# A change to a kernel

A Trainium2 kernel in Tile for eight cores. Each change is traced through the code before it is run; then its result is given, and at the end why.

## The reference

~~~python
import numpy as np
import jax
import jax.numpy as jnp
def _softmax(x, axis=-1):
    return jax.nn.softmax(x, axis=axis)
def _gelu(x):
    return jax.nn.gelu(x, approximate=True)
def _silu(x):
    return jax.nn.silu(x)
def _sigmoid(x):
    return jax.nn.sigmoid(x)
def _layernorm(x, axis=-1, eps=1e-05):
    m = jnp.mean(x, axis=axis, keepdims=True)
    v = jnp.var(x, axis=axis, keepdims=True)
    return (x - m) / jnp.sqrt(v + eps)
def _scatter_add(tgt, idx, src, axis=0):
    return tgt.at[idx].add(src)
def _segment_sum(src, seg, n):
    return jax.ops.segment_sum(src, seg, n)
kernel_name = 'mk_adj_ffn_d1_adj_r2_8df035'
def setup_float32(seed: int=0):
    np.random.seed(seed)
    _w = jnp.asarray
    def _rec_inputs():
        import jax
        import jax.numpy as jnp
        _gk = jax.random.key(0)
        x = 4.136e-05 + 0.9999 * jax.random.normal(jax.random.fold_in(_gk, 1), (4096, 256), jnp.float32)
        _a = jax.random.bernoulli(jax.random.fold_in(_gk, 2), 0.000488281, (4096, 4096))
        _a = jnp.logical_or(_a, jnp.swapaxes(_a, -1, -2))
        _a = jnp.logical_or(_a, jnp.eye(4096, dtype=bool))
        _af = _a.astype(jnp.float32)
        adj = _af
        return (x, adj)
    x, adj = _rec_inputs()
    def _L0_gnn_setup():
        import jax, jax.numpy as jnp
        import numpy as np
        N = 8192
        D_IN = 256
        D_OUT = 256
        AVG_DEG = 32.0
        key = jax.random.key(0)
        k1, k2, k3, k4 = jax.random.split(key, 4)
        p = AVG_DEG / N
        adjacency = (jax.random.uniform(k1, (N, N)) < p).astype(jnp.float32)
        adjacency = jnp.maximum(adjacency, adjacency.T)
        node_degree = jnp.sum(adjacency, axis=1, keepdims=True) + 1.0
        x = jax.random.normal(k2, (N, D_IN), dtype=jnp.float32)
        W = jax.random.normal(k3, (D_IN, D_OUT), dtype=jnp.float32) * (1.0 / np.sqrt(D_IN))
        b = jax.random.normal(k4, (D_OUT,), dtype=jnp.float32) * 0.01
        return {'x': x, 'adjacency': adjacency, 'node_degree': node_degree, 'W': W, 'b': b}
    _L0_gnn_all = _L0_gnn_setup()
    _L0_gnn_in = {k: v for k, v in _L0_gnn_all.items() if k in ('W', 'b')}
    del _L0_gnn_all
    def _L0_ffn_setup():
        import jax, jax.numpy as jnp
        import numpy as np
        IN_DIM = 256
        HID = 512
        E = 16
        TOPK = 2
        key = jax.random.key(0)
        ks = jax.random.split(key, 8)
        s = 0.02
        x = jax.random.normal(ks[0], (4, 1024, IN_DIM), dtype=jnp.float32)
        Wr = jax.random.normal(ks[1], (IN_DIM, E), dtype=jnp.float32) * s
        br = jnp.zeros((E,), dtype=jnp.float32)
        W1 = jax.random.normal(ks[2], (E, IN_DIM, HID), dtype=jnp.float32) * s
        b1 = jnp.zeros((E, HID), dtype=jnp.float32)
        W2 = jax.random.normal(ks[3], (E, HID, IN_DIM), dtype=jnp.float32) * s
        b2 = jnp.zeros((E, IN_DIM), dtype=jnp.float32)
        return {'x': x, 'Wr': Wr, 'br': br, 'W1': W1, 'b1': b1, 'W2': W2, 'b2': b2}
    _L0_ffn_all = _L0_ffn_setup()
    _L0_ffn_in = {k: v for k, v in _L0_ffn_all.items() if k in ('Wr', 'br', 'W1', 'b1', 'W2', 'b2')}
    del _L0_ffn_all
    return {'x': x, 'adj': adj, 'L0_gnn_W': _L0_gnn_in['W'], 'L0_gnn_b': _L0_gnn_in['b'], 'L0_ffn_Wr': _L0_ffn_in['Wr'], 'L0_ffn_br': _L0_ffn_in['br'], 'L0_ffn_W1': _L0_ffn_in['W1'], 'L0_ffn_b1': _L0_ffn_in['b1'], 'L0_ffn_W2': _L0_ffn_in['W2'], 'L0_ffn_b2': _L0_ffn_in['b2']}
def reference_float32(x, adj, L0_gnn_W, L0_gnn_b, L0_ffn_Wr, L0_ffn_br, L0_ffn_W1, L0_ffn_b1, L0_ffn_W2, L0_ffn_b2):
    import jax
    import jax.numpy as jnp
    def _L0_gnn_ref(x, adjacency, node_degree, W, b):
        import jax, jax.numpy as jnp
        import numpy as np
        N = 8192
        D_IN = 256
        D_OUT = 256
        AVG_DEG = 32.0
        n = adjacency.shape[0]
        a_hat = adjacency + jnp.eye(n, dtype=adjacency.dtype)
        dinv = jax.lax.rsqrt(node_degree)
        a_norm = dinv * a_hat * dinv
        pooled = a_norm @ x + x
        return jax.nn.relu(pooled @ W + b)
    def _L0_ffn_ref(x, Wr, br, W1, b1, W2, b2):
        import jax, jax.numpy as jnp
        import numpy as np
        IN_DIM = 256
        HID = 512
        E = 16
        TOPK = 2
        token_shape = x.shape[:-1]
        xf = x.reshape(-1, x.shape[-1])
        T = xf.shape[0]
        logits = xf @ Wr + br
        probs = jax.nn.softmax(logits, axis=-1)
        topk_w, topk_idx = jax.lax.top_k(probs, TOPK)
        topk_w = topk_w / jnp.maximum(topk_w.sum(-1, keepdims=True), 1e-09)
        combine = jnp.zeros((T, E), dtype=xf.dtype).at[jnp.arange(T)[:, None], topk_idx].add(topk_w)
        y = jnp.zeros_like(xf)
        for e in range(E):
            h = jax.nn.gelu(xf @ W1[e] + b1[e], approximate=False)
            o = h @ W2[e] + b2[e]
            y = y + combine[:, e:e + 1] * o
        y = xf + y
        return y.reshape(*token_shape, IN_DIM)
    deg = jnp.maximum((adj != 0).astype(jnp.float32).sum(-1), 1.0)
    x = x + _L0_gnn_ref(_layernorm(x, axis=-1), adj, deg[..., None], L0_gnn_W, L0_gnn_b)
    x = x + _L0_ffn_ref(_layernorm(x, axis=-1)[None], L0_ffn_Wr, L0_ffn_br, L0_ffn_W1, L0_ffn_b1, L0_ffn_W2, L0_ffn_b2)[0]
    return x
_drawn_inputs = setup_float32
def setup_float32(seed=0):
    import zlib
    import numpy as np
    out = dict(_drawn_inputs(seed))
    spreads = {'L0_ffn_br': (0.0, 0.287), 'L0_ffn_b1': (0.0, 0.8), 'L0_ffn_b2': (0.0, 0.272)}
    factors = {'L0_gnn_b': 8.0}
    for name, (base, spread) in spreads.items():
        noise = np.random.default_rng([zlib.crc32(name.encode()), seed]).standard_normal(out[name].shape)
        drawn = base * np.exp(spread * noise) if base else spread * noise
        out[name] = jnp.asarray(drawn.astype(out[name].dtype))
    for name, factor in factors.items():
        out[name] = (out[name] * factor).astype(out[name].dtype)
    return out
def setup_inputs():
    return {k: jnp.asarray(v).astype(jnp.bfloat16) for k, v in setup_float32(0).items()}
def reference(**inputs):
    out = reference_float32(**{k: v.astype(jnp.float32) for k, v in inputs.items()})
    return jax.tree.map(lambda v: v.astype(jnp.bfloat16), out)
~~~

## The kernel

This version passes the check below.

~~~python
import concourse.bass as bass
import concourse.tile as tile
from concourse import mybir
from concourse.masks import make_identity
from concourse.libnrt import PhysicalAddress, get_dma_mask_from_physical, logical_to_physical_core_id
ALU = mybir.AluOpType
ACTF = mybir.ActivationFunctionType
BF = mybir.dt.bfloat16
FP16 = mybir.dt.float16
F32 = mybir.dt.float32
I32 = mybir.dt.int32
U32 = mybir.dt.uint32
U16 = mybir.dt.uint16
AX = mybir.AxisListType
PSUM = bass.MemoryType.PSUM
RG = [list(range(8))]
def input_shard_spec():
    s = ("core_a", "core_b", "hbm")
    return {"adj": (s, None)}
def kernel(tc, ins, outs):
    nc = tc.nc
    x, adj = ins["x"], ins["adj"]
    W, b = ins["L0_gnn_W"], ins["L0_gnn_b"]
    Wr, br = ins["L0_ffn_Wr"], ins["L0_ffn_br"]
    W1, b1, W2, b2 = ins["L0_ffn_W1"], ins["L0_ffn_b1"], ins["L0_ffn_W2"], ins["L0_ffn_b2"]
    out = outs[0]
    V, S, G, T = nc.vector, nc.scalar, nc.gpsimd, nc.tensor
    pid = nc.partition_id()
    SP = [mybir.EngineType.SP]
    NOV = 15
    with tc.sbuf_pool(name="sb", bufs=1) as sb, tc.tile_pool(name="wk", bufs=2) as wk:
        xo = sb.tile([128, 4, 256], BF, name="xo")
        nc.scalar.dma_start(out=xo[:], in_=x[bass.ds(pid * 512, 512), :].rearrange("(t p) d -> p t d", p=128))
        W1sb = [sb.tile([128, 2, 512], BF, name=f"W1_{e}") for e in range(16)]
        W2sb = [sb.tile([128, 4, 256], BF, name=f"W2_{e}") for e in range(16)]
        Wsb = sb.tile([128, 2, 256], BF, name="Wsb")
        Wrsb = sb.tile([128, 2, 16], BF, name="Wrsb")
        bbc = sb.tile([128, 256], BF, name="bbc")
        brbc = sb.tile([128, 16], BF, name="brbc")
        b1sb = sb.tile([16, 512], BF, name="b1sb")
        b2sb = sb.tile([16, 256], BF, name="b2sb")
        nc.scalar.dma_start(out=Wsb[:], in_=W[:, :].rearrange("(r p) d -> p r d", p=128))
        nc.scalar.dma_start(out=Wrsb[:], in_=Wr[:, :].rearrange("(r p) e -> p r e", p=128))
        nc.scalar.dma_start(out=bbc[:], in_=b[:].partition_broadcast(128))
        nc.scalar.dma_start(out=brbc[:], in_=br[:].partition_broadcast(128))
        nc.scalar.dma_start(out=b1sb[:], in_=b1[:, :])
        nc.scalar.dma_start(out=b2sb[:], in_=b2[:, :])
        ident = sb.tile([128, 128], BF, name="ident")
        make_identity(nc, ident[:])
        ones = sb.tile([128, 128], BF, name="ones")
        V.memset(ones[:], 1.0)
        zeros = sb.tile([128, 512], BF, name="zeros")
        V.memset(zeros[:], 0.0)
        epst = sb.tile([128, 1], F32, name="epst")
        V.memset(epst[:], 1e-5)
        tri = sb.tile([128, 128], BF, name="tri")
        G.affine_select(out=tri[:], in_=ones[:], compare_op=ALU.is_gt, fill=0.0, base=0,
                        pattern=[[1, 128]], channel_multiplier=-1)
        def iota(shape, dt, pattern, base=0, cm=0, nm=""):
            t = sb.tile(shape, dt, name=nm)
            G.iota(t[:], pattern=pattern, base=base, channel_multiplier=cm, allow_small_or_imprecise_dtypes=True)
            return t
        ie16 = iota([128, 16], U32, [[1, 16]], nm="ie16")
        it64 = iota([128, 64], FP16, [[1, 64]], base=1, nm="it64")
        itov = iota([128, NOV * 64], FP16, [[1, NOV * 64]], base=1, nm="itov")
        it512 = iota([128, 512], FP16, [[1, 512]], nm="it512")
        ipart = iota([128, 1], F32, [[0, 1]], cm=1, nm="ipart")
        thr = iota([128, 7], F32, [[64, 7]], base=64, nm="thr")
        kk = iota([128, 16], F32, [[1, 16]], nm="kk")
        vals = sb.tile([128, 4, 5], BF, name="vals")
        G.iota(vals[:, :, 0:1], pattern=[[0, 4], [0, 1]], base=0, channel_multiplier=1, allow_small_or_imprecise_dtypes=True)
        G.iota(vals[:, :, 1:2], pattern=[[128, 4], [0, 1]], base=0, channel_multiplier=0, allow_small_or_imprecise_dtypes=True)
        ess = sb.tile([128, 8], F32, name="ess")
        G.iota(ess[0:64, :], pattern=[[2, 8]], base=0, channel_multiplier=0, allow_small_or_imprecise_dtypes=True)
        G.iota(ess[64:128, :], pattern=[[2, 8]], base=1, channel_multiplier=0, allow_small_or_imprecise_dtypes=True)
        xno = sb.tile([128, 4, 256], BF, name="xno")
        h2a = sb.tile([128, 4, 256], BF, name="h2a")
        xb = sb.tile([128, 4, 256], F32, name="xb")
        zb = sb.tile([128, 4, 256], F32, name="zb")
        dinv = sb.tile([128, 4], F32, name="dinv")
        Ma = sb.tile([128, 4, 16], BF, name="Ma")
        oh = sb.tile([128, 4, 2, 16], BF, name="oh")
        lg = sb.tile([128, 4, 16], F32, name="lg")
        mx = sb.tile([128, 4, 8], F32, name="mx")
        R1 = sb.tile([128, 4, 16], FP16, name="R1")
        Pst = sb.tile([128, 4, 1024], BF, name="Pst")
        b1T = sb.tile([128, 4, 16], F32, name="b1T")
        cbT = sb.tile([16, 4, 128], BF, name="cbT")
        def ln_coef(mv, n, nm):
            sd = wk.tile([128, n], F32, name="sd" + nm)
            rs = wk.tile([128, n], F32, name="rs" + nm, bufs=4)
            nmr = wk.tile([128, n], F32, name="nmr" + nm, bufs=4)
            S.activation(sd[:], mv[:, :, 1], ACTF.Sqrt, bias=epst[:], scale=1.0)
            V.reciprocal(rs[:], sd[:])
            V.scalar_tensor_tensor(nmr[:], mv[:, :, 0], -1.0, rs[:], op0=ALU.mult, op1=ALU.mult)
            return rs, nmr
        with tc.tile_pool(name="pp", bufs=1, space=PSUM) as pp:
          with tc.tile_pool(name="fr", bufs=1) as fr:
            xr = fr.tile([128, 32, 256], BF, name="xr")
            xn = fr.tile([128, 32, 256], BF, name="xn")
            AT = [fr.tile([128, 32, 128], BF, name=f"AT{i}") for i in range(4)]
            def ldx(c):
                nc.sync.dma_start(out=xr[:, c * 4:(c + 1) * 4, :],
                                  in_=x[c * 512:(c + 1) * 512, :].rearrange("(t p) d -> p t d", p=128))
            def ldA(it, c):
                nc.sync.dma_start_transpose(out=AT[it][:, c * 16:(c + 1) * 16, :],
                                            in_=adj[it * 128:(it + 1) * 128, c * 2048:(c + 1) * 2048])
            for c in range(4):
                ldx(c)
            ldA(0, 0)
            ldx(4)
            ldx(5)
            ldA(1, 0)
            ldx(6)
            ldx(7)
            ldA(2, 0)
            ldA(3, 0)
            for it in range(4):
                ldA(it, 1)
            for e in range(16):
                nc.sync.dma_start(out=W1sb[e][:], in_=W1[e, :, :].rearrange("(r p) h -> p r h", p=128))
                nc.sync.dma_start(out=W2sb[e][:], in_=W2[e, :, :].rearrange("(r p) h -> p r h", p=128))
            degp = pp.tile([128, 4], F32, name="x")
            T.matmul(degp[:], zeros[:, 0:128], zeros[:, 0:4], start=True, stop=False, skip_group_check=True)
            wu = pp.tile([128, 512], F32, name="tp")
            for c in range(4):
                for k in range(4):
                    T.matmul(wu[:], zeros[:, 0:128], xr[:, c * 4:c * 4 + 2, :].rearrange("p t d -> p (t d)"), start=True, stop=True)
            def ln1(src, dst, n, stats, engs):
                mv = wk.tile([128, n, 2], F32, name="mv", bufs=4)
                for k in range(n):
                    if stats[k] == "S":
                        jk = wk.tile([128, 256], BF, name="jk")
                        e2 = wk.tile([128, 2], F32, name="e2")
                        S.activation(jk[:], src[:, k, :], ACTF.Square, scale=0.0625, accum_out=e2[:, 0:1])
                        S.activation(jk[:], src[:, k, :], ACTF.Identity, scale=1.0 / 256, accum_out=mv[:, k, 0:1])
                        V.tensor_tensor(e2[:, 1:2], mv[:, k, 0:1], mv[:, k, 0:1], op=ALU.mult)
                        V.tensor_tensor(mv[:, k, 1:2], e2[:, 0:1], e2[:, 1:2], op=ALU.subtract)
                        continue
                    st = wk.tile([128, 6], F32, name="st", bufs=4)
                    V.bn_stats(st[:], src[:, k, :])
                    V.bn_aggr(mv[:, k, :], st[:])
                rs, nmr = ln_coef(mv, n, "a")
                for k in range(n):
                    if engs[k] == "S":
                        S.activation(dst[:, k, :], src[:, k, :], ACTF.Identity, bias=nmr[:, k:k + 1], scale=rs[:, k:k + 1])
                    elif engs[k] == "G":
                        G.tensor_scalar(dst[:, k, :], src[:, k, :], rs[:, k:k + 1], nmr[:, k:k + 1], op0=ALU.mult, op1=ALU.add)
                    else:
                        V.tensor_scalar(dst[:, k, :], src[:, k, :], rs[:, k:k + 1], nmr[:, k:k + 1], op0=ALU.mult, op1=ALU.add)
            ln1(xo, xno, 4, "VVVV", "VVSS")
            for c in range(8):
                ln1(xr[:, c * 4:(c + 1) * 4, :], xn[:, c * 4:(c + 1) * 4, :], 4, "SVVV", "SGGV")
            def pre(it):
                xoT = pp.tile([128, 2, 128], BF, name="sm", bufs=2)
                for d in range(2):
                    T.transpose(xoT[:, d, :], xno[:, it, d * 128:(d + 1) * 128], ident[:])
                xoTs = wk.tile([128, 2, 128], BF, name="xoTs")
                S.copy(xoTs[:], xoT[:])
                zw = pp.tile([128, 256], F32, name="zp", bufs=2)
                for d in range(2):
                    T.matmul(zw[:], xoTs[:, d, :], Wsb[:, d, :], start=d == 0, stop=d == 1)
                V.tensor_tensor(zb[:, it, :], zw[:], bbc[:], op=ALU.add)
            plt = [pp.tile([128, 2, 2, 128], F32, name="pl", bufs=2) for _ in range(2)]
            for i in range(2):
                T.matmul(plt[i][:].rearrange("p a b c -> p (a b c)"), zeros[:, 0:128], zeros[:], start=True, stop=False,
                         skip_group_check=True)
            def agg(it, c):
                pl = plt[it // 2][:, it % 2, :, :]
                nz = fr.tile([128, 16, 128], BF, name="nz", bufs=2)
                V.tensor_scalar(nz[:], AT[it][:, c * 16:(c + 1) * 16, :], 0.0, None, op0=ALU.not_equal)
                for k in range(16):
                    jt = c * 16 + k
                    for d in range(2):
                        T.matmul(pl[:, d, :], xn[:, jt, d * 128:(d + 1) * 128], AT[it][:, jt, :], start=False,
                                 stop=c == 1 and k == 15, skip_group_check=True)
                    T.matmul(degp[:, it:it + 1], nz[:, k, :], ones[:, 0:1], start=False, stop=c == 1 and k == 15,
                             skip_group_check=True)
                if c == 0:
                    for d in range(2):
                        T.matmul(pl[:, d, :], xno[:, it, d * 128:(d + 1) * 128], ident[:], start=False, stop=False,
                                 skip_group_check=True)
                return pl
            def post(it, pl):
                plT = wk.tile([128, 2, 128], BF, name="plT")
                S.copy(plT[:], pl[:])
                zp = pp.tile([128, 256], F32, name="zp", bufs=2)
                for d in range(2):
                    T.matmul(zp[:], plT[:, d, :], Wsb[:, d, :], start=d == 0, stop=d == 1)
                dg = wk.tile([128, 1], F32, name="dg")
                V.tensor_scalar(dg[:], degp[:, it:it + 1], 1.0, None, op0=ALU.max)
                V.reciprocal(dinv[:, it:it + 1], dg[:])
                z = wk.tile([128, 256], F32, name="z")
                V.scalar_tensor_tensor(z[:], zp[:], dinv[:, it:it + 1], zb[:, it, :], op0=ALU.mult, op1=ALU.add)
                x1 = wk.tile([128, 256], F32, name="x1")
                V.scalar_tensor_tensor(x1[:], z[:], 0.0, xo[:, it, :], op0=ALU.max, op1=ALU.add)
                st = wk.tile([128, 6], F32, name="st", bufs=4)
                V.bn_stats(st[:], x1[:])
                mv = wk.tile([128, 1, 2], F32, name="mvb")
                V.bn_aggr(mv[:, 0, :], st[:])
                h2 = h2a[:, it, :]
                sd = wk.tile([128, 1], F32, name="sdb")
                S.activation(sd[:], mv[:, :, 1], ACTF.Sqrt, bias=epst[:], scale=1.0)
                if it == 3:
                    rs = wk.tile([128, 1], F32, name="rsb")
                    V.reciprocal(rs[:], sd[:])
                    V.tensor_scalar(h2, x1[:], mv[:, 0, 0:1], rs[:], op0=ALU.subtract, op1=ALU.mult)
                else:
                    rs = wk.tile([128, 1], F32, name="rsb")
                    nm = wk.tile([128, 1], F32, name="nmrb")
                    V.reciprocal(rs[:], sd[:])
                    V.scalar_tensor_tensor(nm[:], mv[:, :, 0], -1.0, rs[:], op0=ALU.mult, op1=ALU.mult)
                    S.activation(h2, x1[:], ACTF.Identity, bias=nm[:], scale=rs[:])
                G.tensor_tensor(xb[:, it, :], x1[:], h2, op=ALU.add)
                tp = pp.tile([128, 2, 128], BF, name="sm", bufs=2)
                for r in range(2):
                    T.transpose(tp[:, r, :], h2[:, r * 128:(r + 1) * 128], ident[:])
                h2T = wk.tile([128, 2, 128], BF, name="h2T")
                S.copy(h2T[:], tp[:])
                lp = pp.tile([128, 16], F32, name="sm", bufs=2)
                for r in range(2):
                    T.matmul(lp[:], h2T[:, r, :], Wrsb[:, r, :], start=r == 0, stop=r == 1)
                V.tensor_tensor(lg[:, it, :], lp[:], brbc[:], op=ALU.add)
                V.max(mx[:, it, :], lg[:, it, :])
                mi = wk.tile([128, 8], U32, name="mi")
                V.max_index(mi[:], mx[:, it, :], lg[:, it, :])
                V.tensor_tensor(oh[:, it, :, :], ie16[:].unsqueeze(1).to_broadcast([128, 2, 16]),
                                mi[:, 0:2].unsqueeze(2).to_broadcast([128, 2, 16]), op=ALU.is_equal)
                rk = pp.tile([128, 16], F32, name="tp")
                for c in range(2):
                    T.matmul(rk[:], tri[:], oh[:, it, c, :], start=c == 0, stop=it == 0 and c == 1)
                for j in range(it):
                    for c in range(2):
                        T.matmul(rk[:], ones[:], oh[:, j, c, :], start=False, stop=j == it - 1 and c == 1)
                V.tensor_tensor(Ma[:, it, :], oh[:, it, 0, :], oh[:, it, 1, :], op=ALU.add)
                V.scalar_tensor_tensor(R1[:, it, :], rk[:], 1.0, Ma[:, it, :], op0=ALU.add, op1=ALU.mult)
                G.tensor_copy(vals[:, it, 2:3], mi[:, 0:1])
            def mkP(it):
                ne = 4 if it == 3 else 8
                for e in range(0, 16, ne):
                    V.tensor_tensor(Pst[:, it, e * 64:(e + ne) * 64].rearrange("p (e s) -> p e s", e=ne),
                                    it64[:].unsqueeze(1).to_broadcast([128, ne, 64]),
                                    R1[:, it, e:e + ne].unsqueeze(2).to_broadcast([128, ne, 64]), op=ALU.is_equal)
            bt = pp.tile([128, 4, 16], BF, name="tp")
            for m in range(4):
                T.transpose(bt[:, m, :], b1sb[:, m * 128:(m + 1) * 128], ident[0:16, 0:16])
            S.copy(b1T[:], bt[:])
            for it in range(4):
                pre(it)
            for it in range(4):
                agg(it, 0)
            for it in range(4):
                post(it, agg(it, 1))
            for it in range(4):
                mkP(it)
          with tc.tile_pool(name="stg", bufs=1, reuse_waits="tile") as sg:
            Pov = sg.tile([128, 4, NOV * 64], BF, name="Pov")
            Wk = [(sg.tile([128, 2, 512], BF, name=f"w1k{k}"), sg.tile([128, 4, 256], BF, name=f"w2k{k}")) for k in range(11)] \
                + [(W1sb[k], W2sb[k]) for k in range(NOV - 11)]
            tiles = [(W1sb[e], W2sb[e]) for e in range(16)] + Wk
            every = [sg.tile([128, 7, 512], BF, name=f"every{h}") for h in range(2)]
            for h in range(2):
                G.memset(every[h][:], 0.0)
            acc = [pp.tile([128, 2, 256], F32, name="pl", bufs=2) for i in range(2)]
            for i in range(2):
                T.matmul(acc[i][:].rearrange("p a b -> p (a b)"), zeros[:, 0:128], zeros[:], start=True, stop=False,
                         skip_group_check=True)
            b1k = sb.tile([128, 4, 16], F32, name="b1k")
            def meta(P, ng, ntile, es, nm):
                tw = pp.tile([128, 8, 5], F32, name="tp")
                for g in range(ng):
                    n = min(128, ntile * 64 - g * 128)
                    for it in range(4):
                        T.matmul(tw[0:n, g, :], P[:, it, g * 128:g * 128 + n], vals[:, it, :], start=it == 0, stop=it == 3)
                tws = sb.tile([128, 8, 5], F32, name="tws" + nm)
                if ntile % 2:
                    V.tensor_copy(tws[:, 0:ng - 1, :], tw[:, 0:ng - 1, :])
                    V.tensor_copy(tws[0:64, ng - 1, :], tw[0:64, ng - 1, :])
                    V.memset(tws[64:128, ng - 1, :], 0.0)
                else:
                    V.tensor_copy(tws[:], tw[:])
                tok = sb.tile([128, 8], F32, name="tok" + nm)
                V.tensor_tensor(tok[:], tws[:, :, 0], tws[:, :, 1], op=ALU.add)
                w = sb.tile([128, 8], F32, name="w" + nm)
                V.tensor_tensor(w[:], tws[:, :, 2], es[:], op=ALU.is_equal)
                V.tensor_tensor(w[:], w[:], tws[:, :, 3], op=ALU.mult)
                V.tensor_tensor(w[:], w[:], tws[:, :, 4], op=ALU.add)
                return tok, w
            xg, hpt, hst, ypt, ot, Ct = {}, {}, {}, {}, {}, {}
            NP = 16
            ntl = lambda i: 1 if i == NP - 1 else 2
            meta_r = {}
            def gather(G_, r):
                P, c0 = (Pst, G_ * 256) if G_ < 4 else (Pov, (G_ - 4) * 256)
                n = 192 if G_ == 7 else 256
                if r == 0:
                    xg[G_] = (pp.tile([128, 2, 256], F32, name="x"), wk.tile([128, 2, 256], BF, name="xg"))
                xgp, x_ = xg[G_]
                for it in range(4):
                    T.matmul(xgp[:, r, 0:n], h2a[:, it, r * 128:(r + 1) * 128], P[:, it, c0:c0 + n],
                             start=it == 0, stop=it == 3)
                if r == 1:
                    S.copy(x_[:, 0, 0:n], xgp[:, 0, 0:n])
                    V.tensor_copy(x_[:, 1, 0:n], xgp[:, 1, 0:n])
            def w1(i):
                k = ntl(i)
                hp = pp.tile([128, 4, 2, 64], F32, name="zp", bufs=2)
                x_ = xg[i // 2][1]
                c = (i % 2) * 128
                for t in range(k):
                    for m in range(4):
                        for r in range(2):
                            T.matmul(hp[:, m, t, :], tiles[2 * i + t][0][:, r, m * 128:(m + 1) * 128],
                                     x_[:, r, c + t * 64:c + t * 64 + 64], start=r == 0, stop=r == 1)
                bT = b1T if i < 8 else b1k
                g = i % 8
                hb = wk.tile([128, 4, 2, 64], F32, name="hb")
                V.tensor_tensor(hb[:, :, 0:k, :], hp[:, :, 0:k, :],
                                bT[:, :, g * 2:g * 2 + k].unsqueeze(3).to_broadcast([128, 4, k, 64]), op=ALU.add)
                hs = wk.tile([128, 4, 2, 64], BF, name="hs")
                S.activation(hs[:, :, 0:k, :], hb[:, :, 0:k, :], ACTF.Gelu)
                hst[i] = hs
            def w2m(i):
                k = ntl(i)
                yp = pp.tile([128, 2, 2, 64], F32, name="sm", bufs=2)
                for t in range(k):
                    for r in range(2):
                        for m in range(4):
                            T.matmul(yp[:, r, t, :], tiles[2 * i + t][1][:, m, r * 128:(r + 1) * 128],
                                     hst[i][:, m, t, :], start=m == 0, stop=m == 3)
                yT = wk.tile([128, 2, 128], BF, name="yT")
                if k == 1:
                    V.memset(yT[:, :, 64:128], 0.0)
                S.copy(yT[:, :, 0:k * 64].rearrange("p r (t s) -> p r t s", s=64), yp[:, :, 0:k, :])
                ypt[i] = yT
            def tr(i):
                tp = pp.tile([128, 2, 128], BF, name="tp")
                for r in range(2):
                    T.transpose(tp[:, r, :], ypt[i][:, r, :], ident[:])
                o = wk.tile([128, 256], BF, name="o", bufs=4)
                S.copy(o[:].rearrange("p (r d) -> p r d", r=2), tp[:])
                ot[i] = o
            def mkC(i):
                tok, w = meta_r[i // 8]
                g = i % 8
                C = wk.tile([128, 512], BF, name="C", bufs=3)
                V.tensor_scalar(C[:], it512[:], tok[:, g:g + 1], w[:, g:g + 1], op0=ALU.is_equal, op1=ALU.mult)
                Ct[i] = C
            def comb(i):
                for it in range(4):
                    T.matmul(acc[it // 2][:, it % 2, :], Ct[i][:, it * 128:(it + 1) * 128], ot[i][:], start=False,
                             stop=i == NP - 1 and it % 2 == 1, skip_group_check=True)
            def ldst(ks):
                for k in ks:
                    ekr = nc.values_load(eki[0:1, k:k + 1], engines=SP, min_val=0, max_val=15)
                    nc.sync.dma_start(out=Wk[k][0][:], in_=W1[bass.ds(ekr, 1), :, :].rearrange("a (r p) h -> p (a r) h", p=128))
                    nc.sync.dma_start(out=Wk[k][1][:], in_=W2[bass.ds(ekr, 1), :, :].rearrange("a (r p) h -> p (a r) h", p=128))
            with tc.manual_schedule(engines={mybir.EngineType.PE}):
                cp = pp.tile([128, 16], F32, name="tp")
                for j in range(4):
                    T.matmul(cp[:], ones[:], Ma[:, j, :], start=j == 0, stop=j == 3)
                gather(0, 0)
                gather(0, 1)
                w1(0)
                cmp = wk.tile([128, 16, 7], F32, name="cmp")
                V.tensor_tensor(cmp[:], cp[:].unsqueeze(2).to_broadcast([128, 16, 7]),
                                thr[:].unsqueeze(1).to_broadcast([128, 16, 7]), op=ALU.is_gt)
                nov = sb.tile([128, 16], F32, name="nov")
                V.reduce_sum(nov[:], cmp[:], axis=AX.X)
                inc_ = sb.tile([128, 16], F32, name="inc_")
                z16 = sb.tile([128, 16], F32, name="z16")
                V.memset(z16[:], 0.0)
                V.tensor_tensor_scan(inc_[:], nov[:], z16[:], 0.0, op0=ALU.add, op1=ALU.add)
                ekc = wk.tile([128, 16, 16], F32, name="ekc")
                V.tensor_tensor(ekc[:], inc_[:].unsqueeze(1).to_broadcast([128, 16, 16]),
                                kk[:].unsqueeze(2).to_broadcast([128, 16, 16]), op=ALU.is_le)
                ek = sb.tile([128, 16], F32, name="ek")
                V.reduce_sum(ek[:], ekc[:], axis=AX.X)
                V.tensor_scalar(ek[:], ek[:], 15.0, None, op0=ALU.min)
                eki = sb.tile([128, 16], I32, name="eki")
                V.tensor_copy(eki[:], ek[:])
                obm = sb.tile([128, 16], F32, name="obm")
                V.tensor_tensor(obm[:], inc_[:], nov[:], op=ALU.subtract)
                V.tensor_scalar(obm[:], obm[:], 64.0, -64.0, op0=ALU.mult, op1=ALU.add)
                av = sb.tile([128, 4, 16], F32, name="av")
                V.tensor_tensor(av[:], R1[:], obm[:].unsqueeze(1).to_broadcast([128, 4, 16]), op=ALU.add)
                V.scalar_tensor_tensor(av[:], R1[:], 64.0, av[:], op0=ALU.is_gt, op1=ALU.mult)
                a1 = sb.tile([128, 4, 16], F32, name="a1")
                V.tensor_tensor(a1[:], av[:], oh[:, :, 0, :], op=ALU.mult)
                q = sb.tile([128, 2, 4], F32, name="q")
                V.reduce_sum(q[:, 0, :], a1[:], axis=AX.X)
                qa = sb.tile([128, 4], F32, name="qa")
                V.reduce_sum(qa[:], av[:], axis=AX.X)
                V.tensor_tensor(q[:, 1, :], qa[:], q[:, 0, :], op=ALU.subtract)
                ldst(range(11))
                nlg = sb.tile([128, 4, 16], F32, name="nlg")
                V.tensor_tensor(nlg[:], lg[:], mx[:, :, 0:1].to_broadcast([128, 4, 16]), op=ALU.subtract)
                ex = sb.tile([128, 4, 16], F32, name="ex")
                S.activation(ex[:], nlg[:], ACTF.Exp)
                gl = sb.tile([128, 1], F32, name="gl")
                S.activation(gl[:], ex[:, 0, 0:1], ACTF.Gelu)
                Z = sb.tile([128, 4], F32, name="Z")
                V.reduce_sum(Z[:], ex[:], axis=AX.X)
                sel = sb.tile([128, 4, 16], F32, name="sel")
                V.tensor_tensor(sel[:], ex[:], Ma[:], op=ALU.mult)
                sm = sb.tile([128, 4], F32, name="sm_")
                V.reduce_sum(sm[:], sel[:], axis=AX.X)
                den = sb.tile([128, 4], F32, name="den")
                V.scalar_tensor_tensor(den[:], Z[:], 1e-9, sm[:], op0=ALU.mult, op1=ALU.max)
                rd = sb.tile([128, 4], F32, name="rd")
                V.reciprocal(rd[:], den[:])
                cb = sb.tile([128, 4, 16], BF, name="cb")
                V.tensor_tensor(cb[:], sel[:], rd[:].unsqueeze(2).to_broadcast([128, 4, 16]), op=ALU.mult)
                w2 = sb.tile([128, 4], F32, name="w2")
                V.scalar_tensor_tensor(w2[:], sm[:], -1.0, rd[:], op0=ALU.add, op1=ALU.mult)
                V.tensor_copy(vals[:, :, 4], w2[:])
                V.tensor_tensor(vals[:, :, 3], rd[:], w2[:], op=ALU.subtract)
                for i in range(NP + 1):
                    if i + 1 < NP:
                        w1(i + 1)
                    if 0 < i:
                        tr(i - 1)
                    if i == 2:
                        ldst(range(11, NOV))
                    if i == 3:
                        for it in range(4):
                            T.matmul(acc[it // 2][:, it % 2, :], cbT[:, it, :], b2sb[:], start=False, stop=False,
                                     skip_group_check=True)
                    if i % 2 == 1 and (i + 3) // 2 < 8:
                        gather((i + 3) // 2, 0)
                    if i % 2 == 0 and 1 <= (i + 2) // 2 < 8:
                        if i == 0:
                            gather(1, 0)
                        gather((i + 2) // 2, 1)
                    if i < NP:
                        w2m(i)
                    if i == 0:
                        meta_r[0] = meta(Pst, 8, 16, ess, "s")
                    if i == 0:
                        for it in range(4):
                            P2 = sg.tile([128, NOV * 64], BF, name="P2", bufs=2)
                            V.tensor_scalar(Pov[:, it, :], itov[:], q[:, 0, it:it + 1], None, op0=ALU.is_equal)
                            V.tensor_scalar(P2[:], itov[:], q[:, 1, it:it + 1], None, op0=ALU.is_equal)
                            (V if it % 2 else G).tensor_tensor(Pov[:, it, :], Pov[:, it, :], P2[:], op=ALU.add)
                    if i == 1:
                        ct = pp.tile([16, 4, 128], BF, name="tp")
                        for it in range(4):
                            T.transpose(ct[:, it, :], cb[:, it, :], ident[:])
                        S.copy(cbT[:], ct[:])
                    if i == 5:
                        E = sb.tile([16, 16], BF, name="E")
                        V.tensor_scalar(E[:], ek[0:16, :], ipart[0:16, :], None, op0=ALU.is_equal)
                        bk = pp.tile([128, 4, 16], F32, name="tp")
                        for m in range(4):
                            T.matmul(bk[:, m, :], b1sb[:, m * 128:(m + 1) * 128], E[:], start=True, stop=True)
                        V.tensor_copy(b1k[:], bk[:])
                        eso = sb.tile([128, 8], F32, name="eso")
                        e2 = ek[:].rearrange("p (g t) -> p g t", t=2)
                        V.tensor_copy(eso[0:64, :], e2[0:64, :, 0])
                        V.tensor_copy(eso[64:128, :], e2[64:128, :, 1])
                    if i == 7:
                        meta_r[1] = meta(Pov, 8, NOV, eso, "o")
                    if i < NP:
                        mkC(i)
                    if 0 < i:
                        comb(i - 1)
            res = [sb.tile([128, 2, 256], BF, name=f"res{i}") for i in range(2)]
            for it in range(4):
                V.tensor_tensor(res[it // 2][:, it % 2, :], acc[it // 2][:, it % 2, :], xb[:, it, :], op=ALU.add)
            for h in range(2):
                nc.scalar.dma_start(out=out[h * 256:(h + 1) * 256, :].rearrange("(q p) d -> p q d", p=128), in_=res[h][:])
            with tc.collective(replica_groups=RG, shared_outs=[e_[:] for e_ in every], sems=2) as cc:
                for arm in tc.SwitchCoreId([mybir.EngineType.Pool], n=256):
                    rank = arm.logical % 8
                    first = arm.logical - rank
                    def phys(r):
                        return logical_to_physical_core_id(first + r, arm.node_id_4)
                    if not rank:
                        cc.wait_entry_barrier(synchronizes=[e_[:] for e_ in every])
                    for h in range(2):
                        if rank:
                            dst = PhysicalAddress.from_phys(phys(0), node_id=arm.node_id_4)
                            cc.remote_dma(every[h][:, rank - 1, :], res[h][:].rearrange("p q d -> p (q d)"),
                                          remote_sem=cc.sems[h], pid=dst.pnc, routing_id=dst.rid,
                                          dma_engine_mask=get_dma_mask_from_physical(int(arm) % 128, phys(0)))
                        else:
                            n = sum(bin(get_dma_mask_from_physical(phys(r), int(arm) % 128)).count("1") for r in range(1, 8))
                            cc.wait_inc(cc.sems[h], n, acquire=[every[h][:]])
            for h in range(2):
                with nc.allow_non_contiguous_dma(reason="rows of 512 bytes"):
                    for q in range(2):
                        (nc.sync if h else nc.scalar).dma_start(
                            out=out[512:4096, :].rearrange("(r h q p) d -> h q p r d", r=7, h=2, q=2, p=128)[h, q],
                            in_=every[h][:, :, q * 256:(q + 1) * 256])
~~~

## The check

Each version is built for the chip and then run in the instruction-level simulator with its race detector on. The run must end, and the outputs must be finite and agree with the reference within bounds. A version can fail by a data race, a semaphore race, a deadlock, NaN or inf, wrong values, a read of memory that it has not written, or a refusal by the build. The simulator fills memory that was never written with NaN and refuses most reads of bytes that still belong to an earlier tile. Tile gives a tile its slot at its first write; tiles of one tag take their slots in the order in which the code first writes them, while other ready work may be reordered; a deadlock over slots is found when the kernel is built. The race detector takes semaphore waits and drains, with what follows from them, as order. Queue order serves between TensorE's matmuls and transposes, except in the row-tile case below; on another engine it does not order a compute instruction's write after an earlier compute instruction's read, whatever the distance. It also counts as data races, when nothing orders them, two engines on one PSUM bank and 32-partition quadrant, reads included; two matmuls from different row tiles of one tiling mode into one bank and quadrant; and two Pool instructions in which different Q7 cores both read or both write the same 16 partitions, the cores being counted from each operand's start partition. A wait on an engine's compute instruction covers its earlier compute instructions. Most reads of SBUF or PSUM bytes last written under another tensor's name are refused, padding included.

## Change 1, to the kernel above

~~~diff
--- before.py
+++ after.py
@@ -53,6 +53,8 @@
         V.memset(zeros[:], 0.0)
         epst = sb.tile([128, 1], F32, name="epst")
         V.memset(epst[:], 1e-5)
+        sq0 = sb.tile([128, 1], F32, name="sq0")
+        S.activation(sq0[:], epst[:], ACTF.Sqrt)
         tri = sb.tile([128, 128], BF, name="tri")
         G.affine_select(out=tri[:], in_=ones[:], compare_op=ALU.is_gt, fill=0.0, base=0,
                         pattern=[[1, 128]], channel_multiplier=-1)
@@ -108,12 +110,12 @@
             for c in range(4):
                 ldx(c)
             ldA(0, 0)
+            ldA(1, 0)
             ldx(4)
             ldx(5)
-            ldA(1, 0)
+            ldA(2, 0)
             ldx(6)
             ldx(7)
-            ldA(2, 0)
             ldA(3, 0)
             for it in range(4):
                 ldA(it, 1)
@@ -124,7 +126,7 @@
             T.matmul(degp[:], zeros[:, 0:128], zeros[:, 0:4], start=True, stop=False, skip_group_check=True)
             wu = pp.tile([128, 512], F32, name="tp")
             for c in range(4):
-                for k in range(4):
+                for k in range(4 if c < 3 else 14):
                     T.matmul(wu[:], zeros[:, 0:128], xr[:, c * 4:c * 4 + 2, :].rearrange("p t d -> p (t d)"), start=True, stop=True)
             def ln1(src, dst, n, stats, engs):
                 mv = wk.tile([128, n, 2], F32, name="mv", bufs=4)
@@ -236,7 +238,7 @@
                 V.scalar_tensor_tensor(R1[:, it, :], rk[:], 1.0, Ma[:, it, :], op0=ALU.add, op1=ALU.mult)
                 G.tensor_copy(vals[:, it, 2:3], mi[:, 0:1])
             def mkP(it):
-                ne = 4 if it == 3 else 8
+                ne = 4 if it > 0 else 8
                 for e in range(0, 16, ne):
                     V.tensor_tensor(Pst[:, it, e * 64:(e + ne) * 64].rearrange("p (e s) -> p e s", e=ne),
                                     it64[:].unsqueeze(1).to_broadcast([128, ne, 64]),
@@ -301,7 +303,7 @@
                              start=it == 0, stop=it == 3)
                 if r == 1:
                     S.copy(x_[:, 0, 0:n], xgp[:, 0, 0:n])
-                    V.tensor_copy(x_[:, 1, 0:n], xgp[:, 1, 0:n])
+                    S.copy(x_[:, 1, 0:n], xgp[:, 1, 0:n])
             def w1(i):
                 k = ntl(i)
                 hp = pp.tile([128, 4, 2, 64], F32, name="zp", bufs=2)
@@ -362,6 +364,28 @@
                 gather(0, 0)
                 gather(0, 1)
                 w1(0)
+                nlg = sb.tile([128, 4, 16], F32, name="nlg")
+                V.tensor_tensor(nlg[:], lg[:], mx[:, :, 0:1].to_broadcast([128, 4, 16]), op=ALU.subtract)
+                ex = sb.tile([128, 4, 16], F32, name="ex")
+                S.activation(ex[:], nlg[:], ACTF.Exp)
+                gl = sb.tile([128, 1], F32, name="gl")
+                S.activation(gl[:], ex[:, 0, 0:1], ACTF.Gelu)
+                Z = sb.tile([128, 4], F32, name="Z")
+                V.reduce_sum(Z[:], ex[:], axis=AX.X)
+                sel = sb.tile([128, 4, 16], F32, name="sel")
+                V.tensor_tensor(sel[:], ex[:], Ma[:], op=ALU.mult)
+                sm = sb.tile([128, 4], F32, name="sm_")
+                V.reduce_sum(sm[:], sel[:], axis=AX.X)
+                den = sb.tile([128, 4], F32, name="den")
+                V.scalar_tensor_tensor(den[:], Z[:], 1e-9, sm[:], op0=ALU.mult, op1=ALU.max)
+                rd = sb.tile([128, 4], F32, name="rd")
+                V.reciprocal(rd[:], den[:])
+                cb = sb.tile([128, 4, 16], BF, name="cb")
+                V.tensor_tensor(cb[:], sel[:], rd[:].unsqueeze(2).to_broadcast([128, 4, 16]), op=ALU.mult)
+                w2 = sb.tile([128, 4], F32, name="w2")
+                V.scalar_tensor_tensor(w2[:], sm[:], -1.0, rd[:], op0=ALU.add, op1=ALU.mult)
+                V.tensor_copy(vals[:, :, 4], w2[:])
+                V.tensor_tensor(vals[:, :, 3], rd[:], w2[:], op=ALU.subtract)
                 cmp = wk.tile([128, 16, 7], F32, name="cmp")
                 V.tensor_tensor(cmp[:], cp[:].unsqueeze(2).to_broadcast([128, 16, 7]),
                                 thr[:].unsqueeze(1).to_broadcast([128, 16, 7]), op=ALU.is_gt)
@@ -393,33 +417,27 @@
                 V.reduce_sum(qa[:], av[:], axis=AX.X)
                 V.tensor_tensor(q[:, 1, :], qa[:], q[:, 0, :], op=ALU.subtract)
                 ldst(range(11))
-                nlg = sb.tile([128, 4, 16], F32, name="nlg")
-                V.tensor_tensor(nlg[:], lg[:], mx[:, :, 0:1].to_broadcast([128, 4, 16]), op=ALU.subtract)
-                ex = sb.tile([128, 4, 16], F32, name="ex")
-                S.activation(ex[:], nlg[:], ACTF.Exp)
-                gl = sb.tile([128, 1], F32, name="gl")
-                S.activation(gl[:], ex[:, 0, 0:1], ACTF.Gelu)
-                Z = sb.tile([128, 4], F32, name="Z")
-                V.reduce_sum(Z[:], ex[:], axis=AX.X)
-                sel = sb.tile([128, 4, 16], F32, name="sel")
-                V.tensor_tensor(sel[:], ex[:], Ma[:], op=ALU.mult)
-                sm = sb.tile([128, 4], F32, name="sm_")
-                V.reduce_sum(sm[:], sel[:], axis=AX.X)
-                den = sb.tile([128, 4], F32, name="den")
-                V.scalar_tensor_tensor(den[:], Z[:], 1e-9, sm[:], op0=ALU.mult, op1=ALU.max)
-                rd = sb.tile([128, 4], F32, name="rd")
-                V.reciprocal(rd[:], den[:])
-                cb = sb.tile([128, 4, 16], BF, name="cb")
-                V.tensor_tensor(cb[:], sel[:], rd[:].unsqueeze(2).to_broadcast([128, 4, 16]), op=ALU.mult)
-                w2 = sb.tile([128, 4], F32, name="w2")
-                V.scalar_tensor_tensor(w2[:], sm[:], -1.0, rd[:], op0=ALU.add, op1=ALU.mult)
-                V.tensor_copy(vals[:, :, 4], w2[:])
-                V.tensor_tensor(vals[:, :, 3], rd[:], w2[:], op=ALU.subtract)
                 for i in range(NP + 1):
                     if i + 1 < NP:
                         w1(i + 1)
                     if 0 < i:
                         tr(i - 1)
+                    if i == 2:
+                        ldst(range(11, NOV))
+                    if i == 3:
+                        for it in range(4):
+                            T.matmul(acc[it // 2][:, it % 2, :], cbT[:, it, :], b2sb[:], start=False, stop=False,
+                                     skip_group_check=True)
+                    if i % 2 == 1 and (i + 3) // 2 < 8:
+                        gather((i + 3) // 2, 0)
+                    if i % 2 == 0 and 1 <= (i + 2) // 2 < 8:
+                        if i == 0:
+                            gather(1, 0)
+                        gather((i + 2) // 2, 1)
+                    if i < NP:
+                        w2m(i)
+                    if i == 0:
+                        meta_r[0] = meta(Pst, 8, 16, ess, "s")
                     if i == 2:
                         ldst(range(11, NOV))
                     if i == 3:
@@ -462,6 +480,11 @@
                         meta_r[1] = meta(Pov, 8, NOV, eso, "o")
                     if i < NP:
                         mkC(i)
+                    if i < 4:
+                        P2 = sg.tile([128, NOV * 64], BF, name="P2", bufs=2)
+                        V.tensor_scalar(Pov[:, i, :], itov[:], q[:, 0, i:i + 1], None, op0=ALU.is_equal)
+                        V.tensor_scalar(P2[:], itov[:], q[:, 1, i:i + 1], None, op0=ALU.is_equal)
+                        G.tensor_tensor(Pov[:, i, :], Pov[:, i, :], P2[:], op=ALU.add)
                     if 0 < i:
                         comb(i - 1)
             res = [sb.tile([128, 2, 256], BF, name=f"res{i}") for i in range(2)]
~~~

### Trace

**Step 1. The hunks, in order.**
1. New `sq0` [128,1] in `sb`, written by a ScalarE Sqrt of `epst`.
2. Order of the SP-queue loads `ldA`/`ldx`.
3. Warm-up trips for `c == 3`: 4 becomes 14, into `wu` (PSUM tag `tp`).
4. `mkP`: `ne = 4` for `it > 0`, on `Pst`.
5. `gather`: the second PSUM evacuation moves from V to S.
6. The `nlg` … `vals[:, :, 3]` block moves in front of `cmp`.
7. The main loop gains 16 lines after `tr(i - 1)`: `ldst`, the b2 matmuls, gathers, `w2m`, `meta`. Tags `x`, `xg`, `sm`, `yT`, `tp`, `twss`, `toks`, `ws`, and `acc`.
8. A `Pov`/`P2` build for `i < 4` after `mkC`.

**Step 2. `sq0`.** `S.activation(sq0[:], epst[:], ACTF.Sqrt)` reads `epst`, written two lines earlier by `V.memset(epst[:], 1e-5)`, a tracked dependence. The result is finite and unread. It costs one small tile.

**Step 3. Load order and warm-up.** All `ldx`/`ldA` pairs write disjoint slices of `xr` and `AT`; the set of calls is still 8 `ldx` and 8 `ldA`. Every transpose stays on `nc.sync`, so there is one transposing stream; the Trainium skill's DMA page puts the corruption between different streams. The 10 extra matmuls read `xr[:, 12:14, :]`, loaded by `ldx(3)`, and each has `start=True` on zero weights; nothing reads `wu`.

**Step 4. `mkP`.** With `ne = 4`, `e` is 0, 4, 8, 12, and the slices `e*64:(e+4)*64` cover 0 to 1024 of `Pst[:, it]`. The content is the same.

**Step 5. `S.copy(x_[:, 1, 0:n], xgp[:, 1, 0:n])`.** ScalarE may read PSUM and write bf16 to SBUF. The copies are now on one engine and write disjoint halves of `x_`. Nothing suspicious remains.

**Step 6. The moved softmax block.** Inputs are `lg`, `mx`, `Ma`, all written in `post`. `ex` feeds `Z`, `sel`, then `sm`, `den`, `rd`, `cb`, `w2`, and `vals` columns 3 and 4, which `meta` reads later. Does an earlier place on V hold up `cp`? V waits on S for `ex`; S needs only `nlg`, and its gather copies need PE matmuls that precede. `cp` in tag `tp` is read afterwards by `cmp`, and no PE result awaited by this block needs tag `tp`. No cycle.

**Step 7. What stands in the loop after hunk 7?** The question is whether the 16 lines were moved or copied. The hunk's minus lines are only the 22 of the `nlg` block. Its trailing context is `if i == 2:`, `ldst(range(11, NOV))`, `if i == 3:`, the head of the old block. The header counts agree: 33 old lines = 3 + 22 + 5 + 3; new is 3 + 5 + 16 + 3 = 27. The next hunk begins at old 462, new 480, offset 18 = 24 − 6, so nothing between was removed. The old block therefore stays, and the loop runs `ldst`, b2 matmuls, gathers, `w2m` and `meta` twice per trip.

**Step 8. Trip `i = 0` by hand.** PE order: `w1(1)`; `gather(1,0)`, `gather(1,1)`; `w2m(0)`; `meta`; then `gather(1,0)`, `gather(1,1)`, `w2m(0)`, `meta` again.
- Tag `x`, one slot: the second `gather(1,0)` makes a new tile; it waits for the two S copies of the first, which need only earlier matmuls.
- Tag `xg`, two slots: `xg[0]`, first `xg[1]`, second `xg[1]`. `xg[0]` is last read by `w1(1)`, already issued, so a slot comes free.
- Tag `yT`, two slots: the first copy is never read, the second is read by `tr(0)` at `i = 1`, ahead of `w2m(1)`.
- `meta`: `twss`, `toks`, `ws` are requested twice in `sb` with `bufs=1`. The first copies' last readers are inside the first `meta`, since `meta_r[0]` is replaced before `mkC(0)`; the second can follow. How `sbuf_pool` treats a repeated name is not printed, but equal tags sharing a slot does not lock here.

**Step 9. Middle trips for gathers.** At `i = 1`, `gather(2, 0)` runs twice: the first `xgp` gets r = 0 and is dropped; the second replaces the dictionary entry, and its r = 0 half is written. At `i = 2`, `gather(2, 1)` runs twice on that second tile; each r = 1 pass has `start=True` on its first matmul, overwrites, and is copied. `has_written` clearing hits the whole bank, but r = 0 has finished and is only read. Same values; `w1(4)` at `i = 3` reads them. The unread first `x_` is never written and needs no slot.

**Step 10. `w2m`, last trips.** `yp` starts each group with `start=m == 0`, so repetition overwrites. At `i = 15`, `k = 1`, both `yT` copies get the memset of columns 64 to 128. At `i = 16` neither runs.

**Step 11. `ldst(range(11, NOV))` at `i = 2`, twice.** It writes `W1sb[0..3]` and `W2sb[0..3]`. Last old readers are `w1(1)` at `i = 0` and the second `w2m(1)` at `i = 1`, both earlier in code. The second load writes identical bytes, ordered as WAW by Tile. The first later reader is tile 27, at `w1(13)`. Harmless.

**Step 12. The b2 matmuls at `i = 3`, twice.** The lines are
`T.matmul(acc[it // 2][:, it % 2, :], cbT[:, it, :], b2sb[:], start=False, stop=False, ...)`.
`acc` was opened once by a zero matmul over the full bank with `start=True`, so the bits are set on all its columns; by the Trainium skill's PSUM page a matmul without `first_mm` then adds. Unlike the gathers and `w2m`, this group does not restart. First pass: `acc += cb @ b2`. Second pass: `acc += cb @ b2` again. Does any line take one away? Only `comb` touches `acc` afterwards, adding, and `res` reads `acc + xb`. So every output row holds the bias term twice.

Size: `b2` is drawn with spread 0.272 by `setup_float32`; the weights in `cb` sum to 1 over two experts, near one half each for small router logits, so the excess is about 0.27 × 0.7 ≈ 0.2 per element. The output, x1 plus a normalised row plus y, has magnitude around 2 to 3. An error of 7 to 10 per cent, finite, lies far above bf16 rounding.

**Step 13. The `Pov` builds.** The old `i == 0` block builds all four rows, and hunk 8 rebuilds row `i` for `i` = 0 to 3: an `is_equal` overwrite, then the Pool add of `P2`. The overwrite resets the row, so nothing doubles. First reader is `gather(4, 0)` at `i = 5`; later writes precede it. Pool's operands all cover partitions 0 to 127, each core on its own 16.

**Step 14. Weighing.** No ordering or slot fault was found: the repeated tiles release without waiting on later PE work. The repeated name in `sb` is the one place where an unseen builder rule could speak first. The repeated b2 accumulation is certain on every schedule and moves every output element. Forecast: the version builds, runs to its end, and is expected to fail the comparison.

Verdict before the run: it gives wrong values (chance of passing: 4 in 100).

### Result

The version gave wrong values.

~~~text
AssertionError: relative error 8.060806e-02 > 2e-2
assert 0.08060806265766877 < 0.02
~~~

## Trying a fix

Step 12 found this: at `i == 3` the bias matmuls add into `acc` twice, and 8.060806e-02 against 2e-2 fits its 7 to 10 per cent. The repair here leaves one copy of the repeated lines; the superseded `Pov` build at `i == 0` is the same slip.

~~~diff
--- before.py
+++ after.py
@@ -439,26 +439,4 @@
                     if i == 0:
                         meta_r[0] = meta(Pst, 8, 16, ess, "s")
-                    if i == 2:
-                        ldst(range(11, NOV))
-                    if i == 3:
-                        for it in range(4):
-                            T.matmul(acc[it // 2][:, it % 2, :], cbT[:, it, :], b2sb[:], start=False, stop=False,
-                                     skip_group_check=True)
-                    if i % 2 == 1 and (i + 3) // 2 < 8:
-                        gather((i + 3) // 2, 0)
-                    if i % 2 == 0 and 1 <= (i + 2) // 2 < 8:
-                        if i == 0:
-                            gather(1, 0)
-                        gather((i + 2) // 2, 1)
-                    if i < NP:
-                        w2m(i)
-                    if i == 0:
-                        meta_r[0] = meta(Pst, 8, 16, ess, "s")
-                    if i == 0:
-                        for it in range(4):
-                            P2 = sg.tile([128, NOV * 64], BF, name="P2", bufs=2)
-                            V.tensor_scalar(Pov[:, it, :], itov[:], q[:, 0, it:it + 1], None, op0=ALU.is_equal)
-                            V.tensor_scalar(P2[:], itov[:], q[:, 1, it:it + 1], None, op0=ALU.is_equal)
-                            (V if it % 2 else G).tensor_tensor(Pov[:, it, :], Pov[:, it, :], P2[:], op=ALU.add)
                     if i == 1:
                         ct = pp.tile([16, 4, 128], BF, name="tp")
~~~

One pass of the bias matmuls remains, so `acc` gains `cb @ b2` once, and gathers, `w2m` and `meta` stand once in their former order. `Pov` row `i` is now built only in trips 0 to 3, ahead of `gather(4, 0)` in trip 5 and `meta` in trip 7. No tile is added. The remaining risk is a second value fault hidden under the first, which the trace gives little reason to expect. Chance of passing: 94 in 100.

The patched version passed the check.

The pass confirms that with one copy of the lines the values agree within the bound. The patch cures the doubled bias, adds no order and keeps the other hunks; the patched version was not run on a chip. It gives up only the superseded four-row `Pov` build. Both deletions came in one edit, so the run proves neither alone. The `i == 3` bias lines were the needed part.

## Why change 1 failed

A matmul without `first_mm` adds wherever the bit is set, by the Trainium skill's PSUM page, so a repeated `start=False` matmul is a second term. Before the change the loop reached the bias matmuls once, in trip 3, and nothing else kept the sum right. The gathers and `w2m` restart their groups, so their repetition was harmless. By the same rule a chip would add twice too (not run).

The trace in hindsight. Step 12 decided it, after step 7 had shown from the hunk header that the block was copied and not moved; both hold.

Steps 8 and 14 left open how `sb` treats the repeated names of the second `meta`. The failing version reached the comparison, so the build neither refused them nor locked on them. The patched version passed, so the lines that it keeps hid no second fault that this check can see; of the other deleted lines the run says nothing alone.

To carry over. When an edit pastes a block earlier in a loop, check from the hunk counts that the old copy went, then ask of each repeated matmul whether it restarts its PSUM group or, with `start=False`, adds a second time.
